# A change to a kernel

A Trainium2 kernel in raw Bass for eight cores. Each change is traced through the code before it is run; then its result is given, and at the end why.

## The inputs

From the reference program:

~~~python
kernel_name = 'mk_seq_postln_d1_jaxref_1024_6555d8'
def setup_inputs(seed: int = 0):
    np.random.seed(seed)
    _w = jnp.asarray
    def _L0_attn_setup():
        import jax, jax.numpy as jnp
        import numpy as np
        B, S, D, H = (2, 2048, 1024, 16)
        HD = D // H
        key = jax.random.key(seed)
        k1, k2, k3 = jax.random.split(key, 3)
        x = jax.random.normal(k1, (B, S, D), dtype=jnp.float32)
        c_attn_kernel = 0.02 * jax.random.normal(k2, (3 * D, D), dtype=jnp.float32)
        c_attn_bias = jnp.zeros((3 * D,), dtype=jnp.float32)
        c_proj_kernel = 0.02 * jax.random.normal(k3, (D, D), dtype=jnp.float32)
        c_proj_bias = jnp.zeros((D,), dtype=jnp.float32)
        return {'hidden_states': x, 'c_attn_kernel': c_attn_kernel, 'c_attn_bias': c_attn_bias, 'c_proj_kernel': c_proj_kernel, 'c_proj_bias': c_proj_bias}
    _L0_attn_in = _L0_attn_setup()
    def _L0_ffn_setup():
        import jax, jax.numpy as jnp
        import numpy as np
        N_EMBD = 1024
        N_STATE = 4096
        key = jax.random.key(seed)
        k_x, k_w1, k_b1, k_w2, k_b2 = jax.random.split(key, 5)
        x = jax.random.normal(k_x, (4, 2048, N_EMBD), dtype=jnp.float32)
        w1 = jax.random.normal(k_w1, (N_EMBD, N_STATE), dtype=jnp.float32) * (1.0 / np.sqrt(N_EMBD))
        b1 = jax.random.normal(k_b1, (N_STATE,), dtype=jnp.float32) * 0.02
        w2 = jax.random.normal(k_w2, (N_STATE, N_EMBD), dtype=jnp.float32) * (1.0 / np.sqrt(N_STATE))
        b2 = jax.random.normal(k_b2, (N_EMBD,), dtype=jnp.float32) * 0.02
        return {'x': x, 'w1': w1, 'b1': b1, 'w2': w2, 'b2': b2}
    _L0_ffn_in = _L0_ffn_setup()
    _d = {
        "L0_attn_hidden_states": _L0_attn_in["hidden_states"],
        "L0_attn_c_attn_kernel": _L0_attn_in["c_attn_kernel"],
        "L0_attn_c_attn_bias": _L0_attn_in["c_attn_bias"],
        "L0_attn_c_proj_kernel": _L0_attn_in["c_proj_kernel"],
        "L0_attn_c_proj_bias": _L0_attn_in["c_proj_bias"],
        "L0_ffn_w1": _L0_ffn_in["w1"],
        "L0_ffn_b1": _L0_ffn_in["b1"],
        "L0_ffn_w2": _L0_ffn_in["w2"],
        "L0_ffn_b2": _L0_ffn_in["b2"],
    }
    _x0 = _d["L0_attn_hidden_states"]
    _d["L0_attn_hidden_states"] = jax.random.normal(jax.random.fold_in(jax.random.key(seed), 1), (8, 4096, 1024), dtype=_x0.dtype)
    del _x0
    return _d
~~~

## The kernel

This version passes the check below.

~~~python
import numpy as np
import ml_dtypes
from collections import deque
import concourse.bass as bass
import concourse.mybir as mybir
from concourse.bass_utils import run_bass_kernel_spmd
F32 = mybir.dt.float32
BF16 = mybir.dt.bfloat16
AF = mybir.ActivationFunctionType
ALU = mybir.AluOpType
AX = mybir.AxisListType
S = 4096
D = 1024
FF = 4096
NPAIR = 8
NG = 8
QB = 512
NKT = 32
TB = 256
NP = 7
NB = S // TB
EPS = 1e-5
HB = 2 * S + 32 * 260
class Lane:
    def __init__(self, nc, eng, name):
        self.eng = eng
        self.sem = nc.alloc_semaphore("s_" + name)
        self.count = 0
        self.items = []
        self.fuse = name in ("act", "dve")
    def put(self, emit, *after, mark=True):
        if mark:
            self.count += 1
        self.items.append((emit, after, (self.sem, 1) if mark else None))
        return (self.sem, self.count) if mark else None
    def dma(self, slot, out, in_, *after):
        slot.value += 16
        self.items.append(
            (lambda e=self.eng: e.dma_start(out=out, in_=in_), after, (slot.sem, 16))
        )
        return (slot.sem, slot.value)
    def run(self):
        seen = {}
        for emit, after, inc in self.items:
            waits = {}
            for tok in after:
                if tok is None:
                    continue
                sem, val = tok
                if seen.get(sem, 0) >= val:
                    continue
                waits[sem] = max(waits.get(sem, 0), val)
            for sem, val in waits.items():
                seen[sem] = val
            todo = list(waits.items())
            held = todo.pop() if (todo and self.fuse) else None
            for sem, val in todo:
                self.eng.wait_ge(sem, val)
            done = emit()
            first, last = done if isinstance(done, tuple) else (done, done)
            if held is not None:
                first.wait_op(held[0], held[1], "sem-ge")
            if inc is not None:
                last.then_inc(inc[0], inc[1])
class Slot:
    def __init__(self, nc, name):
        self.sem = nc.alloc_semaphore("d_" + name)
        self.value = 0
def build_nc():
    nc = bass.Bass("TRN2", target_bir_lowering=False)
    def din(name, shape):
        return nc.dram_tensor(name, shape, F32, kind="ExternalInput").ap()
    x_d = din("x", [S, D])
    xb_d = din("xb", [NG, 128, 8 * QB])
    wqk_d = din("wqk", [NPAIR, 128, 2048])
    wv_d = din("wv", [4, 128, 2048])
    wp_d = din("wp", [D, D])
    w1_d = din("w1", [D, FF])
    w2_d = din("w2", [FF, D])
    bqk_d = din("bqk", [128, 16])
    bv_d = din("bv", [1, D])
    bp_d = din("bp", [1, D])
    b1_d = din("b1", [128, 32])
    b2_d = din("b2", [1, D])
    out_d = nc.dram_tensor("out", [S, D], F32, kind="ExternalOutput").ap()
    attn_d = nc.dram_tensor("attn_s", [128, NPAIR, S], BF16, kind="Internal").ap()
    idb_d = nc.inline_tensor(np.eye(128, dtype=np.float32).astype(ml_dtypes.bfloat16), "idb")
    tri = (np.arange(128)[None, :] >= np.arange(128)[:, None]).astype(np.float32)
    tri_d = nc.inline_tensor(tri.astype(ml_dtypes.bfloat16), "tri")
    def sb(name, cols, dt, parts=128):
        return nc.alloc_sbuf_tensor(name, [parts, cols], dt).ap()
    idb = sb("idb_s", 128, BF16)
    tri_s = sb("tri_s", 128, BF16)
    ones = sb("ones", 128, BF16)
    bqk = sb("bqk_s", 16, F32)
    b1 = sb("b1_s", 32, F32)
    stat = sb("stat", 512, F32)
    cb = sb("cb", 64, F32)
    lnst = sb("lnst", 256, F32)
    cexp = sb("cexp", 4, F32)
    rden = sb("rden", 16, F32)
    bvb = sb("bvb", D, F32)
    wpT = sb("wpT", 8 * 1024, BF16)
    bigA = sb("xT", 8 * S, BF16)
    bigB = sb("qkv", 2 * HB, BF16)
    bigC = sb("work", 27 * 1024, BF16)
    xT = bigA
    w1 = bigA
    q2 = [bigB[:, HB * i : HB * i + S] for i in range(2)]
    k2 = [bigB[:, HB * i + S : HB * i + 2 * S] for i in range(2)]
    va = [bigB[:, HB * i + 2 * S : HB * i + HB] for i in range(2)]
    w2 = [bigB[:, HB * (k // 16) + 1024 * (k % 16) : HB * (k // 16) + 1024 * (k % 16) + 1024]
          for k in range(32)]
    c_at = [0]
    def cut(cols, dt=BF16):
        n = cols * (2 if dt == F32 else 1)
        a = bigC[:, c_at[0] : c_at[0] + n]
        c_at[0] += n
        assert c_at[0] <= 27 * 1024, c_at[0]
        return a.bitcast(F32) if dt == F32 else a
    wqk = [cut(2048) for _ in range(2)]
    wv = [cut(2048) for _ in range(2)]
    pbuf = [cut(1024) for _ in range(NP)]
    attN = [cut(512) for _ in range(2)]
    attC = [cut(512) for _ in range(4)]
    sq = [cut(512) for _ in range(2)]
    work_end = c_at[0]
    c_at[0] = 0
    xbuf = [cut(2048, F32)]
    x2b = cut(2048)
    x2T = [cut(2048)]
    atb = [None, cut(2048)]
    x2T.append(cut(2048))
    xbuf.append(cut(2048, F32))
    c_at[0] = work_end
    atb[0] = cut(2048)
    b2b = cut(D, F32)
    xbuf.insert(1, cut(2048, F32))
    hbuf = [sq[i // 2][:, TB * (i % 2) : TB * (i % 2) + TB] for i in range(4)]
    bpb = bvb
    PS = nc.alloc_psum_tensor("ps", [128, 4096], F32).ap()
    def bank(i):
        return PS[:, 512 * i : 512 * i + 512]
    pe = Lane(nc, nc.tensor, "pe")
    act = Lane(nc, nc.scalar, "act")
    dve = Lane(nc, nc.vector, "dve")
    pool = Lane(nc, nc.gpsimd, "pool")
    sp = Lane(nc, nc.sync, "sp")
    t, v, sc, gp = nc.tensor, nc.vector, nc.scalar, nc.gpsimd
    slots = {}
    def slot(name):
        if name not in slots:
            slots[name] = Slot(nc, name)
        return slots[name]
    ld_x = [None] * NG
    ld_qk = {}
    ld_v = {}
    xTv = xT.rearrange("p (f g c) -> p f g c", f=8, g=NG)
    pool.dma(slot("wqk0"), wqk[0][:, 0:1024], wqk_d[0][:, 0:1024])
    first_x = []
    for f in range(0, 8, 2):
        first_x += [pool.dma(slot(f"x0_{f}"), xTv[:, f : f + 2, 0, :],
                             xb_d[0][:, QB * f : QB * f + 2 * QB].rearrange("p (f c) -> p f c", f=2)), None]
        if f == 2:
            ld_qk[0] = pool.dma(slot("wqk0b"), wqk[0][:, 1024:2048], wqk_d[0][:, 1024:2048])
    ld_q0 = (slots["wqk0"].sem, 16)
    ld_x[0] = first_x[6]
    ld_v[0] = pool.dma(slot("wv0"), wv[0], wv_d[0])
    for g in range(1, NG):
        ld_x[g] = pool.dma(slot(f"x{g}"), xTv[:, :, g, :],
                           xb_d[g].rearrange("p (f c) -> p f c", f=8))
        if g == 1:
            ld_qk[1] = pool.dma(slot("wqk1"), wqk[1], wqk_d[1])
    ld_v[1] = pool.dma(slot("wv1"), wv[1], wv_d[1])
    ld_wp = pool.dma(slot("wp"), wpT.rearrange("p (k c) -> p k c", k=8),
                     wp_d.rearrange("(k p) c -> p k c", p=128))
    ld_bqk = sp.dma(slot("bqk"), bqk, bqk_d, first_x[0])
    ld_tri = sp.dma(slot("tri"), tri_s, tri_d.ap())
    ld_bv = sp.dma(slot("bv"), bvb, bv_d.broadcast_to([128, D]), first_x[4])
    ld_idb = sp.dma(slot("idb"), idb, idb_d.ap())
    ld_b1 = sp.dma(slot("b1"), b1, b1_d)
    t_ones = dve.put(lambda: v.memset(ones, 1.0))
    t_va = [dve.put(lambda i=i: v.memset(
        va[i].rearrange("p (a c) -> p a c", c=65)[:, :, 64:65], 1.0)) for i in range(2)]
    t_cexp = dve.put(lambda: v.memset(cexp, -0.5))
    t_warm = dve.put(lambda: v.memset(sq[0], 0.0))
    def warm():
        for _ in range(30):
            r = t.matmul(bank(6), ones, sq[0], start=True, stop=True)
        return r
    pe.put(warm, t_warm, t_ones)
    gb_free = [None, None]
    gb_next = [0]
    gb_open = [False, False]
    def gbank(opens=False):
        i = gb_next[0]
        if gb_open[i]:
            i = 1 - i
        gb_next[0] = 1 - i
        gb_open[i] = opens
        return i
    t_qk = {}
    t_cb = {}
    t_v = {}
    wqk_done = {}
    wv_done = {}
    q2_done = {}
    va_done = {}
    sq_free = [None, None]
    sq_next = [0]
    t_rd = {}
    t_kmn = {}
    def qk_steps(p, qi, g):
        st = {}
        w = wqk[p % 2]
        def step(fc):
            def go():
                if fc == 0:
                    st["b"] = gbank(True)
                b = st["b"]
                last = fc == 7
                gb_open[b] = not last
                tok = pe.put(
                    lambda: t.matmul(
                        bank(4 + b),
                        w[:, 1024 * qi + 128 * fc : 1024 * qi + 128 * fc + 128],
                        xT[:, S * fc + QB * g : S * fc + QB * g + QB],
                        start=fc == 0, stop=last),
                    *((gb_free[b], ld_q0 if (p, qi) == (0, 0) else ld_qk[p], ld_x[g] if g else None)
                      if fc == 0 else ()),
                    *((first_x[fc],) if g == 0 else ()), mark=last)
                if last:
                    dst = (q2 if qi == 0 else k2)[p % 2][:, QB * g : QB * g + QB]
                    ev = dve.put(
                        lambda: v.tensor_scalar(
                            dst, bank(4 + b), bqk[:, 8 * qi + p : 8 * qi + p + 1], None, ALU.add),
                        tok, ld_bqk, q2_done.get(p - 2))
                    gb_free[b] = ev
                    t_qk[p, qi, g] = ev
                    wqk_done[p] = tok
            return go
        return [(1.0, step(fc)) for fc in range(8)]
    def norm_steps(p, qi, g):
        def square():
            i = sq_next[0]
            sq_next[0] = 1 - i
            src = (q2 if qi == 0 else k2)[p % 2][:, QB * g : QB * g + QB]
            tsq = dve.put(lambda: v.tensor_mul(sq[i], src, src), t_qk[p, qi, g], sq_free[i])
            st["i"], st["t"] = i, tsq
        def summed():
            i, b = st["i"], gbank()
            tok = pe.put(lambda: t.matmul(bank(4 + b), ones, sq[i], start=True, stop=True),
                         st["t"], t_ones, gb_free[b])
            sq_free[i] = tok
            c = 16 * p + 8 * qi + g
            ev = dve.put(lambda: v.reduce_max(stat[:, c : c + 1], bank(4 + b), axis=AX.X), tok)
            gb_free[b] = ev
            t_rd[p, qi, g] = ev
        st = {}
        return square, summed
    def bound(p, g):
        kc = 16 * p + 8 + g
        qc = 16 * p + g
        m = 128 + 8 * p + g
        if g == 0:
            t_kmn[p, g] = dve.put(
                lambda: v.tensor_scalar_mul(stat[:, m : m + 1], stat[:, kc : kc + 1], -0.0625),
                t_rd[p, 1, g])
        else:
            t_kmn[p, g] = dve.put(
                lambda: v.scalar_tensor_tensor(
                    stat[:, m : m + 1], stat[:, kc : kc + 1], -0.0625, stat[:, m - 1 : m],
                    ALU.mult, ALU.min),
                t_rd[p, 1, g], t_kmn[p, g - 1])
        t_cb[p, g] = dve.put(
            lambda: v.scalar_tensor_tensor(
                cb[:, 8 * p + g : 8 * p + g + 1], stat[:, qc : qc + 1], -0.0625,
                stat[:, m : m + 1], ALU.mult, ALU.add),
            t_kmn[p, g], t_rd[p, 0, g])
    def qk_block(p, g):
        sq0, sm0 = norm_steps(p, 0, g)
        sq1, sm1 = norm_steps(p, 1, g)
        def fin():
            sm1()
            bound(p, g)
        out = qk_steps(p, 0, g)
        out.append((0.0, sq0))
        kst = qk_steps(p, 1, g)
        out += kst[:6]
        out.append((1.0, sm0))
        out += kst[6:]
        out.append((0.0, sq1))
        return out, [(1.0, fin)]
    def v_steps(vp, a):
        st = {}
        w = wv[vp % 2]
        def step(h):
            def go():
                if h == 0:
                    st["b"] = gbank(True)
                b = st["b"]
                gb_open[b] = h < 3
                tok = None
                for fc in (2 * h, 2 * h + 1):
                    last = fc == 7
                    tok = pe.put(
                        lambda fc=fc, last=last: t.matmul(
                            bank(4 + b)[:, 0:256],
                            xT[:, S * fc + 128 * a : S * fc + 128 * a + 128],
                            w[:, 256 * fc : 256 * fc + 256],
                            start=fc == 0, stop=last),
                        *((gb_free[b], ld_v[vp], ld_x[a // 4]) if fc == 0 else ()), mark=last)
                if h == 3:
                    ev = dve.put(
                        lambda: v.tensor_tensor(
                            va[vp % 2].rearrange("p (a h c) -> p a h c", a=NKT, h=4)[:, a, :, 0:64],
                            bank(4 + b)[:, 0:256].rearrange("p (h c) -> p h c", h=4),
                            bvb[:, 256 * vp : 256 * vp + 256].rearrange("p (h c) -> p h c", h=4),
                            ALU.add),
                        tok, ld_bv, va_done.get(vp - 2))
                    gb_free[b] = ev
                    t_v[vp, a] = ev
                    wv_done[vp] = tok
            return go
        return [(1.0, step(h)) for h in range(4)]
    def joined(blocks):
        out, tail = [], []
        for work, nxt in blocks:
            out += work[:4] + tail + work[4:]
            tail = nxt
        return out + tail
    def qkv0(g):
        work, tail = qk_block(0, g)
        for a in range(4 * g, 4 * g + 4):
            vs = v_steps(0, a)
            if a == 4 * g:
                vs = vs[:2] + tail + vs[2:]
            work += vs
        return work
    def next_steps(p):
        out = []
        if p + 1 < NPAIR:
            out += joined([qk_block(p + 1, g) for g in range(NG)])
        tiles = {1: (1, 0, 32), 2: (2, 0, 16), 3: (2, 16, 32), 4: (3, 0, 16), 5: (3, 16, 32)}
        if p in tiles:
            vp, lo, hi = tiles[p]
            vs = [s for a in range(lo, hi) for s in v_steps(vp, a)]
            out = vs + out
        return out
    units = [(p, g, j) for p in range(NPAIR) for g in range(NG) for j in range(4 * g + 4)]
    NU = len(units)
    t_st = {}
    t_ex = {}
    t_pv = {}
    uev_tok = [None, None]
    pool_last = [None]
    attC_free = [None] * 4
    t_attn = {}
    def first_col(g, j):
        return max(0, 128 * (j - 4 * g))
    def put_scores(i):
        p, g, j = units[i]
        c0 = first_col(g, j)
        u = i % 2
        def go():
            a = b = None
            for h in range(2):
                b = t.matmul(
                    PS[:, 1024 * u + 512 * h + c0 : 1024 * u + 512 * h + 512],
                    k2[p % 2][64 * h : 64 * h + 64, 128 * j : 128 * j + 128],
                    q2[p % 2][64 * h : 64 * h + 64, QB * g + c0 : QB * g + QB],
                    start=True, stop=True)
                a = a or b
            return a, b
        t_st[i] = pe.put(go, t_ex.get(i - 2), t_qk[p, 0, g], t_qk[p, 1, g])
    def put_exp(i):
        p, g, j = units[i]
        c0 = first_col(g, j)
        u = i % 2
        pb = pbuf[i % NP].rearrange("p (h c) -> p h c", h=2)[:, :, c0:]
        ps = PS[:, 1024 * u : 1024 * u + 1024].rearrange("p (h c) -> p h c", h=2)[:, :, c0:]
        tok = act.put(
            lambda: sc.activation(pb, ps, AF.Exp, bias=cb[:, 8 * p + g : 8 * p + g + 1], scale=0.125),
            t_cb[p, g], t_pv.get(i - NP), t_st[i])
        t_ex[i] = tok
        if j < 4 * g:
            return tok
        def mask():
            a = b = None
            for h in range(2):
                q = pbuf[i % NP][:, 512 * h + c0 : 512 * h + c0 + 128]
                b = v.tensor_tensor(q, q, tri_s, ALU.mult)
                a = a or b
            return a, b
        return dve.put(mask, tok, ld_tri)
    t_p = {}
    turns = deque()
    attN_free = [None] * 2
    def put_values(i):
        p, g, j = units[i]
        last = j == 4 * g + 3
        w = va[(p // 2) % 2]
        def go():
            r = a = None
            for h in range(2):
                o = 260 * j + 65 * (2 * (p % 2) + h)
                for c in range(max(0, j - 4 * g), 4):
                    r = t.matmul(bank(6 + h)[:, 65 * c : 65 * c + 65],
                                 pbuf[i % NP][:, 512 * h + 128 * c : 512 * h + 128 * c + 128],
                                 w[:, o : o + 65], start=j == 0 and c == 0, stop=j == 4 * g + c,
                                 skip_group_check=True)
                    a = a or r
            return a, r
        t_pv[i] = pe.put(go, t_p[i], t_v[p // 2, j], *((uev_tok[0], *t_va) if j == 0 else ()))
        if last:
            q2_done[p] = va_done[p // 2] = t_pv[i]
            divide(p, g, t_pv[i])
            turns.append((i, p, g))
    def divide(p, g, tok):
        n = (NG * p + g) % 2
        acc = PS[:, 3072:4096].rearrange("p (h c) -> p h c", h=2)[:, :, 0:260].rearrange(
            "p h (q e) -> p h q e", q=4)
        r = rden[:, 8 * n : 8 * n + 8].rearrange("p (h q o) -> p h q o", h=2, q=4)
        rc = dve.put(lambda: v.reciprocal(r, acc[:, :, :, 64:65]), tok)
        uev_tok[0] = dve.put(
            lambda: v.tensor_tensor(attN[n].rearrange("p (q h e) -> p h q e", q=4, h=2),
                                    acc[:, :, :, 0:64], r.broadcast_to([128, 2, 4, 64]), ALU.mult),
            rc, attN_free[n])
    def turn_block(p, g):
        k = NG * p + g
        u = gbank()
        pb = bank(4 + u).bitcast(BF16)
        done = uev_tok[0]
        def go():
            r = a = None
            for c in range(4):
                r = t.transpose(pb[:, 128 * c : 128 * c + 128], attN[k % 2][:, 128 * c : 128 * c + 128], idb)
                a = a or r
            return a, r
        attN_free[k % 2] = tok = pe.put(go, done, gb_free[u], ld_idb)
        gb_free[u] = ev = dve.put(lambda: v.tensor_copy(attC[k % 4], pb[:, 0:512]), tok, attC_free[k % 4])
        t_attn[p, g] = attC_free[k % 4] = sp.dma(
            slot(f"at{k % 4}"), attn_d[:, p, QB * g : QB * g + QB], attC[k % 4], ev)
    ld_w1 = []
    ld_w2 = []
    def load_w1():
        for f in range(8):
            ld_w1.append(pool.dma(
                slot(f"w1_{f}"), w1[:, FF * f : FF * f + FF], w1_d[128 * f : 128 * f + 128, :],
                wqk_done[NPAIR - 1], wv_done[3], ld_w1[f - 2] if f > 1 else None))
    def load_w2(lo, hi, *after):
        for c in range(lo, hi):
            ld_w2.append(pool.dma(
                slot(f"w2_{c}"), bigB[:, HB * (c // 8) + 2048 * (c % 8) : HB * (c // 8) + 2048 * (c % 8) + 2048]
                .rearrange("p (k c) -> p k c", k=2),
                w2_d[256 * c : 256 * c + 256, :].rearrange("(k p) c -> p k c", p=128),
                (ld_w1 + ld_w2)[-3], *after))
    ld_vec = {}
    block_mem = [None, (), ()]
    t_x = {}
    t_at = {}
    st_out = {}
    t_atfree = {}
    t_xT = {}
    x2T_free = {}
    def load_x(b):
        n = b % 3
        if b == 0:
            ld_vec["bp"] = sp.dma(slot("bp"), bpb, bp_d.broadcast_to([128, D]), t_v[3, NKT - 1])
            ld_vec["b2"] = sp.dma(slot("b2"), b2b, b2_d.broadcast_to([128, D]), va_done[2])
            block_mem[0] = (wqk_done[NPAIR - 1], wqk_done[NPAIR - 2], wv_done[2], wv_done[3])
        t_x[b] = sp.dma(slot(f"xr{n}"), xbuf[n].rearrange("p (c f) -> p c f", c=2),
                        x_d[TB * b : TB * b + TB, :].rearrange("(c p) f -> p c f", p=128),
                        st_out.get(b - 3), *(block_mem[n] if b < 3 else ()))
    def load_at(b):
        t_at[b] = sp.dma(slot(f"ar{b % 2}"), atb[b % 2].rearrange("p (k c) -> p k c", k=8),
                         attn_d[:, :, TB * b : TB * b + TB],
                         t_attn[NPAIR - 1, b // 2], t_attn[NPAIR - 2, b // 2], t_atfree.get(b - 2),
                         *((end_pe,) if b == 1 else ()))
    def load_block(b):
        if b < NB:
            load_x(b)
            load_at(b)
    pj_free = [None, None]
    pj_next = [0]
    t_y = {}
    t_pre = {}
    t_x2 = {}
    t_x2b = {}
    x2b_free = [None, None]
    def add_bias(b):
        n = b % 3
        for c in range(2):
            pool_last[0] = t_pre[b, c] = pool.put(
                lambda c=c: gp.tensor_tensor(
                    xbuf[n][:, 1024 * c : 1024 * c + 1024], xbuf[n][:, 1024 * c : 1024 * c + 1024],
                    bpb, ALU.add),
                t_x[b], ld_vec["bp"], pool_last[0])
    def norm_of(b, c, which, after):
        n = b % 3
        o = 64 * which + 32 * c
        y = xbuf[n][:, 1024 * c : 1024 * c + 1024]
        bs = [dve.put(lambda h=h: v.bn_stats(lnst[:, o + 6 * h : o + 6 * h + 6],
                                             y[:, 512 * h : 512 * h + 512]), after[h]) for h in range(2)]
        ag = dve.put(lambda: v.bn_aggr(lnst[:, o + 12 : o + 14], lnst[:, o : o + 12]), *bs)
        ve = dve.put(lambda: v.tensor_scalar_add(lnst[:, o + 14 : o + 15], lnst[:, o + 13 : o + 14], EPS), ag)
        pool_last[0] = rs = pool.put(lambda: gp.tensor_tensor(lnst[:, o + 16 : o + 17], lnst[:, o + 14 : o + 15],
                                               cexp[:, 0:1], ALU.pow), ve, t_cexp, pool_last[0])
        nm = dve.put(lambda: v.scalar_tensor_tensor(
            lnst[:, o + 17 : o + 18], lnst[:, o + 12 : o + 13], -1.0, lnst[:, o + 16 : o + 17],
            ALU.mult, ALU.mult), rs)
        return lnst[:, o + 16 : o + 17], lnst[:, o + 17 : o + 18], nm
    def proj_steps(b, early=False):
        n = b % 3
        out = []
        for c in range(2):
            for oh in range(2):
                st = {}
                def step(k, c=c, oh=oh, st=st):
                    def go():
                        if k == 0:
                            if early:
                                st["b"] = gbank(True)
                            else:
                                st["b"] = pj_next[0]
                                pj_next[0] = 1 - pj_next[0]
                        u = st["b"]
                        if early:
                            gb_open[u] = k < 7
                        out_bank, held = (bank(4 + u), gb_free) if early else (bank(6 + u), pj_free)
                        tok = pe.put(
                            lambda: t.matmul(
                                out_bank, atb[b % 2][:, 256 * k + 128 * c : 256 * k + 128 * c + 128],
                                wpT[:, 1024 * k + 512 * oh : 1024 * k + 512 * oh + 512],
                                start=k == 0, stop=k == 7),
                            *((held[u], t_at[b], ld_wp) if k == 0 else ()), mark=k == 7)
                        if k == 7:
                            y = xbuf[n][:, 1024 * c + 512 * oh : 1024 * c + 512 * oh + 512]
                            held[u] = t_y[b, c, oh] = dve.put(
                                lambda: v.tensor_tensor(y, out_bank, y, ALU.add), tok, t_pre[b, c])
                            t_atfree[b] = tok
                            if oh == 1:
                                norm1(b, c)
                    return go
                out += [(1.0, step(k)) for k in range(8)]
        return out
    def norm1(b, c):
        n = b % 3
        scl, sft, nm = norm_of(b, c, 0, [t_y[b, c, 0], t_y[b, c, 1]])
        y = xbuf[n][:, 1024 * c : 1024 * c + 1024]
        t_x2b[b, c] = dve.put(
            lambda: v.tensor_scalar(x2b[:, 1024 * c : 1024 * c + 1024], y, scl, sft, ALU.mult, ALU.add),
            nm, x2b_free[c])
        aff = dve.put(lambda: v.tensor_scalar(y, y, scl, sft, ALU.mult, ALU.add), nm, t_x2b[b, c])
        pool_last[0] = t_x2[b, c] = pool.put(
            lambda: gp.tensor_tensor(y, y, b2b, ALU.add), aff, ld_vec["b2"], pool_last[0])
    def turn_steps(b, early=False):
        out = []
        for c in range(2):
            def go(c=c):
                if early:
                    u = gbank()
                    pb, held = bank(4 + u).bitcast(BF16), gb_free
                else:
                    u = pj_next[0]
                    pj_next[0] = 1 - u
                    pb, held = bank(6 + u).bitcast(BF16), pj_free
                def turns():
                    r = a = None
                    for f in range(8):
                        r = t.transpose(pb[:, 128 * f : 128 * f + 128],
                                        x2b[:, 1024 * c + 128 * f : 1024 * c + 128 * f + 128], idb)
                        a = a or r
                    return a, r
                tok = pe.put(turns, t_x2b[b, c], held[u], ld_idb)
                x2b_free[c] = tok
                held[u] = t_xT[b, c] = dve.put(
                    lambda: v.tensor_copy(
                        x2T[b % 2].rearrange("p (f c) -> p f c", f=8)[:, :, 128 * c : 128 * c + 128],
                        pb.rearrange("p (f c) -> p f c", f=8)),
                    tok, x2T_free.get(b - 2))
            out.append((2.0, go))
        return out
    for c, go in qkv0(0):
        go()
    fill = deque()
    credit = [0.0]
    rate = [0.0]
    def run_fill(all_=False):
        while fill and (all_ or credit[0] >= fill[0][0]):
            c, go = fill.popleft()
            credit[0] -= c
            go()
        if all_ or not fill:
            credit[0] = 0.0
    waiting = deque()
    put_scores(0)
    for i, (p, g, j) in enumerate(units):
        if j == 0:
            if p == 0:
                run_fill(all_=True)
                if g + 1 < NG:
                    fill.extend(qkv0(g + 1))
                    rate[0] = 34.0 / (4 * g + 3)
                else:
                    fill.extend(next_steps(0))
                    rate[0] = sum(c for c, _ in fill) / 28.0
            elif g == 0:
                run_fill(all_=True)
                if p + 1 < NPAIR and p + 1 not in ld_qk:
                    ld_qk[p + 1] = pool.dma(slot(f"wqk{(p + 1) % 2}"), wqk[(p + 1) % 2], wqk_d[p + 1],
                                            wqk_done[p - 1])
                if p in (2, 4):
                    vp = p // 2 + 1
                    ld_v[vp] = pool.dma(slot(f"wv{vp % 2}"), wv[vp % 2], wv_d[vp], wv_done[vp - 2])
                fill.extend(next_steps(p))
                rate[0] = sum(c for c, _ in fill) / 138.0
            if p == NPAIR - 1 and g == 0:
                load_x(0)
                load_x(1)
                add_bias(0)
                load_w1()
            if p == NPAIR - 1 and g == 1:
                load_w2(0, 8, q2_done[NPAIR - 2])
            if p == NPAIR - 1 and g == 3:
                load_at(0)
            if p == NPAIR - 1 and g == 6:
                fill.extend(proj_steps(0, True) + [(10.0, lambda: None)] + turn_steps(0, True))
                rate[0] = 0.9
        if p == 0 and g == NG - 1 and j == 28:
            run_fill(all_=True)
        if i + 1 < NU:
            if units[i + 1][0] != p:
                run_fill(all_=True)
            elif p == 0 and units[i + 1][1] != g:
                run_fill(all_=True)
            put_scores(i + 1)
        t_p[i] = put_exp(i)
        credit[0] += rate[0]
        run_fill()
        waiting.append(i)
        hold = 3 if units[waiting[0]][2] == 0 and i + 1 < NU else 2
        while waiting and i - waiting[0] >= hold:
            put_values(waiting.popleft())
            hold = 2
        while turns and i - turns[0][0] >= 5:
            turn_block(*turns.popleft()[1:])
    while waiting:
        put_values(waiting.popleft())
    while turns:
        turn_block(*turns.popleft()[1:])
    end_pe = t_pv[NU - 1]
    end_turn = attN_free[(NPAIR * NG - 1) % 2]
    block_mem[2] = (end_pe, end_turn)
    load_at(1)
    load_w2(8, 16, end_pe, t_at[1])
    load_block(2)
    add_bias(1)
    pj_free[0] = pj_free[1] = uev_tok[0]
    f1_free = [gb_free[0], gb_free[1]]
    t_f1 = {}
    t_h = {}
    h_free = [None] * 4
    f2_free = [None] * 4
    f2_free[0] = f2_free[1] = t_ex[NU - 2]
    f2_free[2] = f2_free[3] = t_ex[NU - 1]
    def put_f1(ui):
        b, hc = divmod(ui, 32)
        def go():
            r = a = None
            for f in range(8):
                r = t.matmul(bank(4 + ui % 2)[:, 0:TB],
                             w1[:, FF * f + 128 * hc : FF * f + 128 * hc + 128],
                             x2T[b % 2][:, TB * f : TB * f + TB], start=f == 0, stop=f == 7)
                a = a or r
            return a, r
        t_f1[ui] = pe.put(go, f1_free[ui % 2], t_xT[b, 0], t_xT[b, 1], *(ld_w1 if ui == 0 else ()))
        x2T_free[b] = t_f1[ui]
        f1_free[ui % 2] = t_h[ui] = act.put(
            lambda: sc.activation(hbuf[ui % 4], bank(4 + ui % 2)[:, 0:TB], AF.Gelu, bias=b1[:, hc : hc + 1]),
            t_f1[ui], h_free[ui % 4], ld_b1)
    def put_f2(ui):
        b, hc = divmod(ui, 32)
        def go():
            r = a = None
            for c in range(2):
                for oh in range(2):
                    r = t.matmul(bank(2 * c + oh), hbuf[ui % 4][:, 128 * c : 128 * c + 128],
                                 w2[hc][:, 512 * oh : 512 * oh + 512],
                                 start=hc == 0, stop=hc == 31)
                    a = a or r
            return a, r
        tok = pe.put(go, t_h[ui], ld_w2[hc // 2], *(f2_free if hc == 0 else ()))
        h_free[ui % 4] = tok
        return tok
    def finish(b, tok):
        n = b % 3
        sts = []
        for c in range(2):
            ys = []
            for oh in range(2):
                y = xbuf[n][:, 1024 * c + 512 * oh : 1024 * c + 512 * oh + 512]
                f2_free[2 * c + oh] = dve.put(
                    lambda c=c, oh=oh, y=y: v.tensor_tensor(y, bank(2 * c + oh), y, ALU.add),
                    tok, t_x2[b, c])
                ys.append(f2_free[2 * c + oh])
            sts.append(ys)
        fin = []
        for c in range(2):
            scl, sft, nm = norm_of(b, c, 1, sts[c])
            y = xbuf[n][:, 1024 * c : 1024 * c + 1024]
            fin.append(dve.put(
                lambda y=y, scl=scl, sft=sft: v.tensor_scalar(y, y, scl, sft, ALU.mult, ALU.add), nm))
        st_out[b] = sp.dma(slot(f"st{n}"), out_d[TB * b : TB * b + TB, :].rearrange("(c p) f -> p c f", p=128),
                           xbuf[n].rearrange("p (c f) -> p c f", c=2), *fin)
    extra = deque()
    credit = 0.0
    put_f1(0)
    put_f1(1)
    for ui in range(32 * NB):
        b, hc = divmod(ui, 32)
        if hc == (4 if b == 0 else 0) and b + 1 < NB:
            extra.extend(proj_steps(b + 1))
        if hc == 20 and b + 1 < NB:
            extra.extend(turn_steps(b + 1))
        if hc == 2 and b + 2 < NB:
            add_bias(b + 2)
        credit += 2.0
        while extra and credit >= extra[0][0]:
            c, go = extra.popleft()
            credit -= c
            go()
        if not extra:
            credit = 0.0
        tok = put_f2(ui)
        if ui + 2 < 32 * NB:
            put_f1(ui + 2)
        if hc == 31:
            finish(b, tok)
            load_block(b + 3)
    for name, s_ in slots.items():
        if name.startswith("st"):
            sp.items.append((lambda: None, ((s_.sem, s_.value),), None))
    with nc.Block() as blk:
        @blk.tensor
        def _(eng):
            pe.run()
        @blk.scalar
        def _(eng):
            act.run()
        @blk.vector
        def _(eng):
            dve.run()
        @blk.gpsimd
        def _(eng):
            pool.run()
        @blk.sync
        def _(eng):
            sp.run()
    return nc
def make_in_maps(inputs, n_cores=8):
    x = np.ascontiguousarray(inputs["L0_attn_hidden_states"])
    wqkv = np.asarray(inputs["L0_attn_c_attn_kernel"])
    bqkv = np.asarray(inputs["L0_attn_c_attn_bias"])
    c = np.ascontiguousarray
    shared = {
        "wqk": c(wqkv[: 2 * D].reshape(2, 8, 128, 8, 128).transpose(1, 4, 0, 3, 2)).reshape(8, 128, 2048),
        "wv": c(wqkv[2 * D :].reshape(4, 256, 8, 128).transpose(0, 3, 2, 1)).reshape(4, 128, 2048),
        "wp": c(np.asarray(inputs["L0_attn_c_proj_kernel"]).T),
        "w1": c(inputs["L0_ffn_w1"]),
        "w2": c(inputs["L0_ffn_w2"]),
        "bqk": c(bqkv[: 2 * D].reshape(16, 128).T),
        "bv": c(bqkv[2 * D :]).reshape(1, D),
        "bp": c(inputs["L0_attn_c_proj_bias"]).reshape(1, D),
        "b1": c(np.asarray(inputs["L0_ffn_b1"]).reshape(32, 128).T),
        "b2": c(inputs["L0_ffn_b2"]).reshape(1, D),
    }
    maps = []
    for i in range(n_cores):
        xb = c(x[i].reshape(NG, QB, 8, 128).transpose(0, 3, 2, 1)).reshape(NG, 128, 8 * QB)
        maps.append(dict(shared, x=c(x[i]), xb=xb))
    return maps
def kernel(**inputs):
    n_cores = 8
    nc = build_nc()
    in_maps = make_in_maps(inputs, n_cores)
    res = run_bass_kernel_spmd(nc, in_maps, core_ids=list(range(n_cores)))
    return np.stack([r["out"] for r in res.results], axis=0)
~~~

## The check

Each version is built for the chip and then run in the instruction-level simulator with its race detector on. The run must end, and the outputs must be finite and agree with the reference within bounds. A version can fail by a data race, a semaphore race, a deadlock, NaN or inf, wrong values, a read of memory that it has not written, or a refusal by the build. The simulator fills memory that was never written with NaN and refuses most reads of bytes that still belong to an earlier tile.

## Change 1, to the kernel above

~~~diff
--- before.py
+++ after.py
@@ -18,6 +18,7 @@
 NKT = 32
 TB = 256
 NP = 7
+GAP = 3.0
 NB = S // TB
 EPS = 1e-5
 HB = 2 * S + 32 * 260
@@ -207,6 +208,7 @@
     q2_done = {}
     va_done = {}
     sq_free = [None, None]
+    t_sq = [None, None]
     sq_next = [0]
     t_rd = {}
     t_kmn = {}
@@ -337,15 +339,104 @@
                 vs = vs[:2] + tail + vs[2:]
             work += vs
         return work
+    def two_tiles(lhs0, rhs0, out0, lhs1, rhs1, out1, start, stop, after, mark):
+        def go():
+            x = t.matmul(out0, lhs0, rhs0, start=start, stop=stop, skip_group_check=True)
+            y = t.matmul(out1, lhs1, rhs1, start=start, stop=stop, skip_group_check=True)
+            return x, y
+        return pe.put(go, *after, mark=mark)
+    def qk_pairs(p, g):
+        w = wqk[p % 2]
+        st = {}
+        def step(n):
+            def go():
+                turned, fc = divmod(n, 8)
+                if n == 0:
+                    gb_open[0] = gb_open[1] = True
+                qi0, qi1 = (1, 0) if turned else (0, 1)
+                o0 = 1024 * qi0 + 128 * fc
+                o1 = 1024 * qi1 + 128 * fc
+                xs = slice(S * fc + QB * g, S * fc + QB * g + QB)
+                tok = two_tiles(
+                    w[0:64, o0 : o0 + 128], xT[0:64, xs], bank(4 + qi0),
+                    w[64:128, o1 : o1 + 128], xT[64:128, xs], bank(4 + qi1),
+                    n == 0, n == 15,
+                    (gb_free[0], gb_free[1], ld_qk[p], ld_x[g]) if n == 0 else (st.get(7),) if n == 8 else (),
+                    n in (7, 15))
+                st[n] = tok
+                if n == 15:
+                    for qi in range(2):
+                        dst = (q2, k2)[qi][p % 2][:, QB * g : QB * g + QB]
+                        gb_free[qi] = t_qk[p, qi, g] = dve.put(
+                            lambda qi=qi, dst=dst: v.tensor_scalar(
+                                dst, bank(4 + qi), bqk[:, 8 * qi + p : 8 * qi + p + 1], None, ALU.add),
+                            tok, ld_bqk, q2_done.get(p - 2))
+                    for qi in range(2):
+                        src = (q2, k2)[qi][p % 2][:, QB * g : QB * g + QB]
+                        t_sq[qi] = dve.put(lambda qi=qi, src=src: v.tensor_mul(sq[qi], src, src),
+                                           t_qk[p, qi, g], sq_free[qi])
+                    wqk_done[p] = tok
+                    gb_open[0] = gb_open[1] = False
+                return n == 7
+            return go
+        return [(1.0 + (GAP if n == 0 else 0.0), step(n)) for n in range(16)]
+    def norm_pair(p, g):
+        def go():
+            for qi in range(2):
+                tok = pe.put(lambda qi=qi: t.matmul(bank(4 + qi), ones, sq[qi], start=True, stop=True),
+                             t_sq[qi], t_ones, gb_free[qi])
+                sq_free[qi] = tok
+                c = 16 * p + 8 * qi + g
+                gb_free[qi] = t_rd[p, qi, g] = dve.put(
+                    lambda qi=qi, c=c: v.reduce_max(stat[:, c : c + 1], bank(4 + qi), axis=AX.X), tok)
+            bound(p, g)
+        return [(3.0 + GAP, go)]
+    def v_pairs(vp, a):
+        w = wv[vp % 2]
+        st = {}
+        def step(n):
+            def go():
+                turned, fc = divmod(n, 8)
+                if n == 0:
+                    gb_open[0] = gb_open[1] = True
+                b0, b1 = (1, 0) if turned else (0, 1)
+                c0, c1 = (S * fc + 128 * (a + b0), S * fc + 128 * (a + b1))
+                ws = slice(256 * fc, 256 * fc + 256)
+                tok = two_tiles(
+                    xT[0:64, c0 : c0 + 128], w[0:64, ws], bank(4 + b0)[:, 0:256],
+                    xT[64:128, c1 : c1 + 128], w[64:128, ws], bank(4 + b1)[:, 0:256],
+                    n == 0, n == 15,
+                    (gb_free[0], gb_free[1], ld_v[vp], ld_x[a // 4]) if n == 0 else (st.get(7),) if n == 8 else (),
+                    n in (7, 15))
+                st[n] = tok
+                if n == 15:
+                    for b in range(2):
+                        gb_free[b] = t_v[vp, a + b] = dve.put(
+                            lambda b=b: v.tensor_tensor(
+                                va[vp % 2].rearrange("p (a h c) -> p a h c", a=NKT, h=4)[:, a + b, :, 0:64],
+                                bank(4 + b)[:, 0:256].rearrange("p (h c) -> p h c", h=4),
+                                bvb[:, 256 * vp : 256 * vp + 256].rearrange("p (h c) -> p h c", h=4),
+                                ALU.add),
+                            tok, ld_bv, va_done.get(vp - 2))
+                    wv_done[vp] = tok
+                    gb_open[0] = gb_open[1] = False
+                return n == 7
+            return go
+        return [(0.5 + (GAP if n == 0 else 0.0), step(n)) for n in range(16)]
+    def next_qk(p, lo, hi):
+        out = []
+        for g in range(lo, hi):
+            out += qk_pairs(p, g) + norm_pair(p, g)
+        return out
     def next_steps(p):
+        tiles = {1: (1, 0, 32), 2: (2, 0, 16), 3: (2, 16, 32), 4: (3, 0, 16), 5: (3, 16, 32)}
         out = []
-        if p + 1 < NPAIR:
-            out += joined([qk_block(p + 1, g) for g in range(NG)])
-        tiles = {1: (1, 0, 32), 2: (2, 0, 16), 3: (2, 16, 32), 4: (3, 0, 16), 5: (3, 16, 32)}
         if p in tiles:
             vp, lo, hi = tiles[p]
-            vs = [s for a in range(lo, hi) for s in v_steps(vp, a)]
-            out = vs + out
+            for a in range(lo, hi, 2):
+                out += v_pairs(vp, a)
+        if p + 1 < NPAIR:
+            out += next_qk(p + 1, 0, NG)
         return out
     units = [(p, g, j) for p in range(NPAIR) for g in range(NG) for j in range(4 * g + 4)]
     NU = len(units)
@@ -373,6 +464,7 @@
                 a = a or b
             return a, b
         t_st[i] = pe.put(go, t_ex.get(i - 2), t_qk[p, 0, g], t_qk[p, 1, g])
+        order[1] = True
     def put_exp(i):
         p, g, j = units[i]
         c0 = first_col(g, j)
@@ -396,22 +488,41 @@
     t_p = {}
     turns = deque()
     attN_free = [None] * 2
-    def put_values(i):
+    halves = deque()
+    order = [0, False]
+    first_half = {}
+    def queue_values(i):
+        halves.extend([(i, True), (i, False)])
+    def run_halves():
+        while halves and (halves[0][1] or order[1]):
+            i, first = halves.popleft()
+            if not first:
+                order[0] = 1 - order[0]
+            put_half(i, order[0], first)
+            order[1] = False
+    def put_half(i, swap, first):
         p, g, j = units[i]
         last = j == 4 * g + 3
         w = va[(p // 2) % 2]
         def go():
             r = a = None
-            for h in range(2):
-                o = 260 * j + 65 * (2 * (p % 2) + h)
-                for c in range(max(0, j - 4 * g), 4):
+            for c in range(max(0, j - 4 * g), 4):
+                for half in range(2):
+                    h = half ^ swap
+                    o = 260 * j + 65 * (2 * (p % 2) + h)
+                    rows = slice(64 * half, 64 * half + 64)
                     r = t.matmul(bank(6 + h)[:, 65 * c : 65 * c + 65],
-                                 pbuf[i % NP][:, 512 * h + 128 * c : 512 * h + 128 * c + 128],
-                                 w[:, o : o + 65], start=j == 0 and c == 0, stop=j == 4 * g + c,
-                                 skip_group_check=True)
+                                 pbuf[i % NP][rows, 512 * h + 128 * c : 512 * h + 128 * c + 128],
+                                 w[rows, o : o + 65], start=first and j == 0 and c == 0,
+                                 stop=not first and j == 4 * g + c, skip_group_check=True)
                     a = a or r
             return a, r
-        t_pv[i] = pe.put(go, t_p[i], t_v[p // 2, j], *((uev_tok[0], *t_va) if j == 0 else ()))
+        after = (t_p[i], t_v[p // 2, j], *((uev_tok[0], *t_va) if j == 0 else ())) if first else ()
+        tok = pe.put(go, *(after if first else (first_half.pop(i),)))
+        if first:
+            first_half[i] = tok
+            return
+        t_pv[i] = tok
         if last:
             q2_done[p] = va_done[p // 2] = t_pv[i]
             divide(p, g, t_pv[i])
@@ -590,7 +701,9 @@
         while fill and (all_ or credit[0] >= fill[0][0]):
             c, go = fill.popleft()
             credit[0] -= c
-            go()
+            order[1] = True
+            if go() and not all_:
+                break
         if all_ or not fill:
             credit[0] = 0.0
     waiting = deque()
@@ -601,10 +714,9 @@
                 run_fill(all_=True)
                 if g + 1 < NG:
                     fill.extend(qkv0(g + 1))
-                    rate[0] = 34.0 / (4 * g + 3)
-                else:
-                    fill.extend(next_steps(0))
-                    rate[0] = sum(c for c, _ in fill) / 28.0
+                lo, hi = {4: (0, 1), 5: (1, 2), 6: (2, 4), 7: (4, 8)}.get(g, (0, 0))
+                fill.extend(next_qk(1, lo, hi))
+                rate[0] = sum(c for c, _ in fill) / (4 * g + 3)
             elif g == 0:
                 run_fill(all_=True)
                 if p + 1 < NPAIR and p + 1 not in ld_qk:
@@ -627,8 +739,7 @@
             if p == NPAIR - 1 and g == 6:
                 fill.extend(proj_steps(0, True) + [(10.0, lambda: None)] + turn_steps(0, True))
                 rate[0] = 0.9
-        if p == 0 and g == NG - 1 and j == 28:
-            run_fill(all_=True)
+        run_halves()
         if i + 1 < NU:
             if units[i + 1][0] != p:
                 run_fill(all_=True)
@@ -636,17 +747,24 @@
                 run_fill(all_=True)
             put_scores(i + 1)
         t_p[i] = put_exp(i)
+        run_halves()
         credit[0] += rate[0]
         run_fill()
         waiting.append(i)
         hold = 3 if units[waiting[0]][2] == 0 and i + 1 < NU else 2
         while waiting and i - waiting[0] >= hold:
-            put_values(waiting.popleft())
+            queue_values(waiting.popleft())
             hold = 2
-        while turns and i - turns[0][0] >= 5:
+        while turns and i - turns[0][0] >= 5 and not gb_open[0] and not gb_open[1]:
             turn_block(*turns.popleft()[1:])
+            order[1] = True
     while waiting:
-        put_values(waiting.popleft())
+        queue_values(waiting.popleft())
+    while halves:
+        run_halves()
+        if halves:
+            pe.put(lambda: t.matmul(bank(4)[:, 0:128], ones, idb, start=True, stop=True), gb_free[0], mark=False)
+            order[1] = True
     while turns:
         turn_block(*turns.popleft()[1:])
     end_pe = t_pv[NU - 1]
~~~

### Trace

1. The hunks, in order.
- `GAP = 3.0`, `t_sq`: a fill cost and two token holders.
- `two_tiles`, `qk_pairs`, `norm_pair`, `v_pairs`, `next_qk`: K=64 row-tile matmul pairs into banks 4 and 5, 16 steps, PE tokens at n=7 and n=15. They write q2, k2, va, sq, stat and set `gb_open`, `gb_free`.
- `next_steps`: now built from `v_pairs` and `next_qk`.
- `put_scores`: sets `order[1]`.
- `put_values` becomes `put_half`: each unit splits into two PE puts on rows 0:64 and 64:128, banks 6 and 7, with `t_pv[i]` set only on the second half.
- `run_fill`: sets `order[1]` and breaks after step n=7.
- Main loop: for p=0, `next_qk(1, ...)` is appended after `qkv0(g+1)` at g=4..7. The flush at j=28 is removed. There are two `run_halves()` calls, and turns are gated on both `gb_open` being false.
- Tail: a dummy matmul into bank 4 with `mark=False`.

2. Operands and sums in `qk_pairs`. For n<8, rows 0:64 go with the q weights to bank 4 and rows 64:128 with the k weights to bank 5. For n≥8 they swap. Each bank therefore gets 8 chunks from each half, the full K. Both matmuls at n=0 have `start`, in different banks. lhsT and rhs start on the same partition, 0 or 64. `v_pairs` does the same with tiles a and a+1, where a is even, so `ld_x[a // 4]` covers both. At the swap, n=8 waits on `st.get(7)`, so row tiles never share a bank unsynchronised.

3. First scores of `norm_pair`. Bank 4+qi is written by the rows 64:128 or rows 0:64 tile at n=15, then by a full matmul that waits `gb_free[qi]`. That token is the DVE evacuation, which waits on `tok`. `sq[qi]` is written after `sq_free[qi]` and read after `t_sq[qi]`. At p=0 `qkv0` alternates `sq_next` an even number of times and finishes its tail before `next_qk` in the deque, so sq is not shared while in use. The order holds through those tokens.

4. `gbank()` with both banks open. `qkv0` items precede the pair items in `fill`, and turns are gated, so no `gbank` call falls inside an open pair. With turns gated only on `gb_open`, a turn between `qk_pairs` and `norm_pair` waits `gb_free[u]` and replaces it, and the norm matmul then waits on the copy.

5. Timing of halves. At the end of iteration i, unit i-2 is queued. At i+1 the first `run_halves` issues its first half and clears `order[1]`. `put_scores` sets it, and the second `run_halves` issues the second half. So `t_pv[i-2]` exists during iteration i+1. A j=0 unit is held to 3, and then units k and k+1 are queued together at the end of k+3:
- k+4: first(k), then second(k) and first(k+1).
- k+5: second(k+1) if fill ran, then first(k+2), then second(k+2).
If fill did not run, only one second half issues per iteration and the lag stays one longer.

6. Does the lag outrun `t_pv.get(i - NP)` with NP=7? `put_exp(i)` writes `pbuf[i % 7]` and gets None if unit i-7 is not finished. The base lag is second(i-3) after `put_exp(i)`. Each group start adds one iteration without a second half, and an iteration in which fill or a turn set `order[1]` recovers one. Every group yields one `turn_block`, which sets `order[1] = True`, so each group recovers one even when fill is empty, as at p=7, g=0..5. The lag stays at about 4 to 5, under 7.

7. Banks 6/7 between halves. The second half waits `first_half.pop(i)`. The first half of i+1 uses the same `order[0]` as the second half of i, so rows 0:64 stay on the same bank. Under swap=0 the first half gives h0 rows 0:64 and h1 rows 64:128, and the flip supplies the other halves. At j=0, c=0 both banks get `start`. Columns c=1..3 overwrite on cleared bits, and the second half accumulates. A first half at j=0 waits `uev_tok[0]`, which `divide` set when the previous second half was put, since the deque keeps order. The sums are complete.

8. `q2_done.get(p - 2)` in `qk_pairs`. At p's g=0, j=0 (iteration i0), `next_steps(p)` queues `qk_pairs(p+1, 0)`, which writes q2/k2[(p+1)%2] at n=15 and needs `q2_done[p-1]`, set at second(i0-1), near i0+2 or i0+3. For p=6 no v tiles precede it. The total cost is 8×(19+6)=200, so the rate is 200/138=1.45. Reaching n=15 costs 19, about 13 iterations, so the token is present. For va, `va_done.get(vp-2)` at p=2 has rate (8×11+200)/138=2.09 and n=15 costs 11, so it arrives at about i0+5. By then `va_done[0]` holds unit i0-1's token, with one to two iterations of margin. Even the older value from p=0 would be superseded in time.

9. attN and `turns`. `divide` for group k writes `attN[k % 2]` after `attN_free[n]`, and `turn_block` reads `done = uev_tok[0]` at put time. Gating can now delay a turn. Does a turn slip past a later `divide`? The `turns` entry for unit i is pushed near i+3 and is due at i+5. With rate 1.45 a pair stays open for about 15/1.45 ≈ 10 iterations.

10. Running p=6 by hand, with i0=0. Credit after iteration t is 1.449(t+1).
- Step n=0 (cost 4) fires at t=2 (4.35), opening both banks.
- n=15 needs cumulative 19, reached at t=13 (20.3). At t=12 credit is 18.8, so the banks are open at the end of iterations 2 to 12.
- The last unit of p=5 is -1. Its divide (k=47, attN[1]) comes at about t=2, and its turn is due at t=4 but is blocked until t=13.
- Group (6,0) is units 0..3. Its divide (k=48, attN[0]) comes at about t=7.
- Group (6,1) is units 4..11. Its divide (k=49, attN[1]) comes at second(11), at t=14 or later.
- The turn of k=47 at the end of t=13 precedes it by one iteration. It waits the later `uev_tok`, which is harmless.
For p=1 the rate is (16×11+200)/138=2.72 and pairs close within 3 to 6 iterations. For later groups the spacing is 12 or more.

11. Turns during blocking, as a correction to step 6. At p=6, t=2..12, fill runs every iteration and sets `order[1]`, so the lag is recovered. At p=0, g≤3 the `qkv0` steps leave one bank open, and turns now wait for both to be closed. The flush at each group end closes them: `run_fill(all_=True)` comes in the last iteration, and fill is empty afterwards. Turn k therefore issues by the end of group k+1, before divide k+2. The same holds for the early projection at p=7.

12. The tail. After the loop, `run_halves` stalls on a second half and a dummy matmul writes bank 4[0:128] after `gb_free[0]`, unmarked. It has no wait on `ld_idb` or `t_ones`, but earlier PE puts waited on both. The last `turn_block` may then write bank 4 with full-array transposes after waiting `uev_tok`, which follows later PE completions. The Trainium skill, TensorE page, states that matmuls complete in program order. `gb_free[0]` is the evacuation of block 0's early turn or an earlier attC copy, and it is waited on.

13. Adjacent tiles. `put_scores` writes banks 0–3 and the pairs write 4/5 or 6/7. A second half directly followed by a first half keeps each row tile on its own bank. A first half at j=0 after a divide also waits.

14. Weighing. No fault is certain. The riskiest access is the `attN[1]` reuse at p=6, which holds by one iteration and is closed by `attN_free[n]` being set at t=13. Next is the row-tile swap, closed by `st.get(7)` and `first_half.pop(i)`. The version is expected to pass, with a race the likeliest alternative.

Verdict before the run: it passes the check (chance of passing: 62 in 100).

### Result

The version passed the check. It also gave the right result on a Trainium2 chip.

## Why change 1 passed

A near version failed with a data race:

~~~text
PsumBankConflict: PSUM bank conflict (core 0): PE WRITE(ps) and the earlier PE WRITE(ps) both use PSUM bank 7, partitions 0-31, and nothing orders them: the earlier instruction is PE instruction #148 and engine PE is only synchronized with PE instructions through #122. PSUM collision: two Tensor Engine matmuls from different row tiles (stationary operands at SBUF partitions 64 and 0, tiling mode 64x128) write the same PSUM bank quadrant (partitions 0-127 and 0-127) without ordering. The PE array runs different row tiles of one tiling mode concurrently; on trn2 this is NRT error 1004 (PSUM_COLLISION) at 4 or more fp32 columns per matmul and silently wrong sums at 1-2 columns.
[cut]
~~~

From that version to this one (the hunks that bear on the fault; 5 others are left out):

~~~diff
--- before.py
+++ after.py
@@ -361,5 +362,7 @@
                     w[64:128, o1 : o1 + 128], xT[64:128, xs], bank(4 + qi1),
                     n == 0, n == 15,
-                    (gb_free[0], gb_free[1], ld_qk[p], ld_x[g]) if n == 0 else (), n == 15)
+                    (gb_free[0], gb_free[1], ld_qk[p], ld_x[g]) if n == 0 else (st.get(7),) if n == 8 else (),
+                    n in (7, 15))
+                st[n] = tok
                 if n == 15:
                     for qi in range(2):
@@ -402,5 +407,7 @@
                     xT[64:128, c1 : c1 + 128], w[64:128, ws], bank(4 + b1)[:, 0:256],
                     n == 0, n == 15,
-                    (gb_free[0], gb_free[1], ld_v[vp], ld_x[a // 4]) if n == 0 else (), n == 15)
+                    (gb_free[0], gb_free[1], ld_v[vp], ld_x[a // 4]) if n == 0 else (st.get(7),) if n == 8 else (),
+                    n in (7, 15))
+                st[n] = tok
                 if n == 15:
                     for b in range(2):
@@ -483,4 +491,5 @@
     halves = deque()
     order = [0, False]
+    first_half = {}
     def queue_values(i):
         halves.extend([(i, True), (i, False)])
@@ -510,6 +519,7 @@
             return a, r
         after = (t_p[i], t_v[p // 2, j], *((uev_tok[0], *t_va) if j == 0 else ())) if first else ()
-        tok = pe.put(go, *after, mark=not first)
+        tok = pe.put(go, *(after if first else (first_half.pop(i),)))
         if first:
+            first_half[i] = tok
             return
         t_pv[i] = tok
~~~

The rule comes from the Trainium skill, PSUM page, and the message repeats it: different row tiles may not write one bank at once, and software must synchronise them. Program order on PE is not enough.

The exposed spot is the swap in `put_half`. With `order[0]` at 0, the first half sends rows 64:128 to bank 7, since `h = half ^ swap`. After the flip, the second half sends rows 0:64 to bank 7. That fits the message (bank 7, partitions 64 and 0), so instruction #148 is likely in a first half.

The near version put both halves with `mark=not first` and gave the second an empty `after`. The first half had no token, and the PE work that `order[1]` places between the halves ordered nothing. Here every half is marked, the increment rides on its last matmul, and the second half waits on `first_half.pop(i)`. The next first half keeps `order[0]`, so each tile stays on its bank.

`st.get(7)` at n=8 gives the same protection for banks 4 and 5. A conflict there without it is not run: the message names bank 7 only. The original `put_values` needed no such wait, because its matmuls used all 128 rows. The chip run gave the right result.

The trace in hindsight. Step 7 decided it, with step 2 for banks 4 and 5. Step 14 ranked the swap below `attN` reuse, though the near run failed at the swap.

Step 1, "after `qkv0(g+1)` at g=4..7", is false at g=7: `qkv0(g + 1)` needs `g + 1 < NG`, so `next_qk(1, 4, 8)` stands alone there.

Step 8, "one to two iterations of margin": `va_done[0]` is set at i0+2 and read at i0+5, three iterations.

Step 11, "g≤3": `qkv0(g + 1)` fills at g=0..6. "The same holds for the early projection at p=7" is false: the group-end flush needs `p == 0` or a change of p. At p=7 turns pass when `gb_open[u] = k < 7` clears, after costs 8, 16, 24 and 32 at rate 0.9.

The result settles the `pbuf` lag.

To carry over. When a change splits a contraction into 64-row tiles, list for each PSUM bank which row tile writes it. At every point where the row tile changes within one tiling mode and one bank quadrant, check for a wait that covers the earlier matmul (on its token, or on one such as `gb_free` whose instruction waited for it) or an explicit drain; other PE work in between is not an ordering for the detector.
